# A change to a kernel

A Trainium2 kernel in Tile for eight cores. Each change is traced through the code before it is run; then its result is given, and at the end why.

## The inputs

From the reference program:

~~~python
kernel_name = 'mk_flamingo_gated_d2_seqx_r8_4fc3f5'
~~~

The reference program's inputs, by name, type and shape, before any split over the cores:

~~~text
x: bfloat16 [16, 128, 128]
ctx_1024: bfloat16 [16, 120, 128]
g_xattn: bfloat16 [2]
g_ffn: bfloat16 [2]
L0_xattn_Wq: bfloat16 [128, 128]
L0_xattn_bq: bfloat16 [128]
L0_xattn_Wk: bfloat16 [128, 128]
L0_xattn_bk: bfloat16 [128]
L0_xattn_Wv: bfloat16 [128, 128]
L0_xattn_bv: bfloat16 [128]
L0_xattn_Wo: bfloat16 [128, 128]
L0_xattn_bo: bfloat16 [128]
L0_ffn_norm_scale: bfloat16 [128]
L0_ffn_wg: bfloat16 [128, 16]
L0_ffn_bg: bfloat16 [16]
L0_ffn_w1: bfloat16 [16, 128, 256]
L0_ffn_b1: bfloat16 [16, 256]
L0_ffn_w2: bfloat16 [16, 128, 128]
L0_ffn_b2: bfloat16 [16, 128]
L1_xattn_Wq: bfloat16 [128, 128]
L1_xattn_bq: bfloat16 [128]
L1_xattn_Wk: bfloat16 [128, 128]
L1_xattn_bk: bfloat16 [128]
L1_xattn_Wv: bfloat16 [128, 128]
L1_xattn_bv: bfloat16 [128]
L1_ffn_W_exp: bfloat16 [128, 512]
L1_ffn_b_exp: bfloat16 [512]
L1_ffn_up_weights: bfloat16 [9, 256, 2, 2]
L1_ffn_up_bias: bfloat16 [512]
L1_ffn_down_weights: bfloat16 [9, 256, 2, 2]
L1_ffn_W_con: bfloat16 [512, 128]
L1_ffn_b_con: bfloat16 [128]
L1_ffn_down_bias: bfloat16 [128]
~~~

## The kernel

This version passes the check below.

~~~python
import math
import numpy as np
import ml_dtypes
import concourse.bass as bass
from concourse import mybir
ACTF = mybir.ActivationFunctionType
ALU = mybir.AluOpType
AX = mybir.AxisListType
F32 = mybir.dt.float32
BF16 = mybir.dt.bfloat16
CORES = ("core_a", "core_b", "hbm")
S, M, D, E = 128, 120, 128, 16
EPS = 1e-5
BIG = 3.0e38
def input_shard_spec():
    return {"x": (CORES, None, None), "ctx_1024": (CORES, None, None)}
C_ID = 0
C_MASK = 128
C_EROW = 132
C_N = 136
def _consts():
    c = np.zeros((128, C_N), np.float32)
    p = np.arange(128)
    c[p, C_ID + p] = 1
    for i in range(4):
        c[:, C_MASK + i] = (p % 32) // 8 == i
        c[:, C_EROW + i] = p % 32 == i
    return c.astype(ml_dtypes.bfloat16)
def _sel():
    z = np.zeros((128, 18, 128), np.float32)
    p = np.arange(128)
    for k in range(7):
        lo = 2 ** k
        n, c = p // (2 * lo), p // lo % 2
        if k < 4:
            z[n[c == 0], 2 * k, p[c == 0]] = 1
            z[n[c == 1], 2 * k + 1, p[c == 1]] = 1
        else:
            z[c * 2 ** (6 - k) + n, 4 + k, p] = 1
        z[2 * (p % lo) + c, 11 + k, p] = 1
    return z.reshape(128, 18 * 128).astype(ml_dtypes.bfloat16)
def kernel(tc, ins, outs):
    nc = tc.nc
    out = outs[0]
    cst = nc.inline_tensor(_consts(), name="ctab")
    csel = nc.inline_tensor(_sel(), name="ctab2")
    kclamp = 1.702 * 7.0 / (1.0 + math.exp(-1.702 * 7.0))
    with (
        tc.manual_schedule(),
        tc.tile_pool(name="w", bufs=1) as w,
        tc.tile_pool(name="a", bufs=1) as a,
        tc.tile_pool(name="ps", bufs=1, space=bass.MemoryType.PSUM) as ps,
    ):
        def prep(shape=(128, 512), dt=F32, tag="prep"):
            return ps.tile(list(shape), dt, name=tag, bufs=2 if tag in ("big0", "big1") else 1)
        def small(b, shape=(128, 512), dt=F32):
            return ps.tile(list(shape), dt, name=f"small{b}", bufs=1)
        def big(b, shape=(128, 512)):
            return ps.tile(list(shape), F32, name=f"big{b}", bufs=2)
        def sb(b, shape, dt, name, bufs=1):
            return a.tile(list(shape), dt, name=f"{name}_{b}", bufs=bufs)
        def tile(name, shape, dt=BF16):
            return w.tile(list(shape), dt, name=name)
        def load(t, src, eng=nc.sync):
            eng.dma_start(out=t, in_=src)
        row = lambda n: ins[n].rearrange("(r d) -> r d", d=128)
        colv = lambda n: ins[n].rearrange("(r p) -> p r", p=128)
        x_in = tile("x_in", [128, 2, 128])
        ct = tile("ct", [128, C_N])
        wk, wq, wv, wo = [tile(n, [128, 128]) for n in ("wk", "wq", "wv", "wo")]
        ctx = tile("ctx", [128, 2, 128])
        cols = tile("cols", [128, 14])
        brow = tile("brow", [1, 3, 128])
        gat = tile("gat", [128, 4])
        wg = tile("wg", [128, 16])
        bg = tile("bg", [128, 16])
        w1 = tile("w1", [128, E, 256])
        w2 = tile("w2", [128, E, 128])
        b2 = tile("b2", [16, 128])
        zs = tile("zs", [128, 18, 128])
        ut = tile("ut", [64, 16 * 127])
        dt_ = tile("dt_", [128, 1016])
        uv = tile("uv", [128, 2, 2, 4])
        dv = tile("dv", [128, 2, 2, 4])
        wexp = tile("wexp", [128, 512])
        wcon = tile("wcon", [128, 4, 128])
        wq1, wk1, wv1 = [tile(n, [128, 128]) for n in ("wq1", "wk1", "wv1")]
        brow2 = tile("brow2", [2, 128])
        upw = ins["L1_ffn_up_weights"].rearrange("k q a b -> k (q a b)")
        dnw = ins["L1_ffn_down_weights"].rearrange("k q a b -> k (q a b)")
        uoff = [16 * (2 ** k - 1) for k in range(7)]
        doff = [sum(2 ** (9 - q) for q in range(k)) for k in range(7)]
        w1d = ins["L0_ffn_w1"].rearrange("e h d -> h e d")
        ones = tile("ones", [128, 128])
        nc.vector.memset(ones[:], 1.0)
        hot = tile("hot", [128, 512])
        nc.gpsimd.memset(hot[:], 1.0)
        def heat(n, cols=512, tag="spare"):
            heater = prep((128, 512), F32, tag)
            for _ in range(n):
                nc.tensor.matmul(heater[:, 0:cols], hot[:, 0:128], hot[:, 0:cols], start=True, stop=True)
        load(x_in[:], ins["x"].rearrange("b s d -> s b d"))
        load(ct[:], cst[:, :])
        load(wk[:], ins["L0_xattn_Wk"][:, :])
        load(ctx[:M], ins["ctx_1024"].rearrange("b s d -> s b d"))
        load(wq[:], ins["L0_xattn_Wq"][:, :])
        load(cols[:, 1:2], colv("L0_xattn_bk"))
        load(cols[:, 0:1], colv("L0_xattn_bq"))
        load(wv[:], ins["L0_xattn_Wv"][:, :])
        load(wo[:], ins["L0_xattn_Wo"][:, :])
        load(wk1[:], ins["L1_xattn_Wk"][:, :])
        load(wq1[:], ins["L1_xattn_Wq"][:, :])
        load(cols[:, 4:5], colv("L1_xattn_bk"))
        load(cols[:, 3:4], colv("L1_xattn_bq"))
        load(gat[:, 0:2], ins["g_xattn"].rearrange("(a e) -> a e", a=1).broadcast_to([128, 2]))
        load(gat[:, 2:4], ins["g_ffn"].rearrange("(a e) -> a e", a=1).broadcast_to([128, 2]))
        load(cols[:, 13:14], colv("L0_xattn_bv"))
        load(brow[:, 1], row("L0_xattn_bo"))
        load(wv1[:], ins["L1_xattn_Wv"][:, :])
        load(brow[:, 2], row("L1_xattn_bv"))
        for t in range(2):
            load(uv[:, t], upw[7 + t].rearrange("(n o f) -> o n f", n=2, f=4))
        for t in range(2):
            load(dv[:, t], dnw[7 + t].rearrange("(n o f) -> o n f", n=2, f=4))
        zsd = csel[:, :].rearrange("p (z q) -> p z q", q=128)
        def up_load(k, eng):
            f = 4 * 2 ** k
            nn = 2 ** (6 - k)
            for c in range(2 if k >= 4 else 1):
                load(ut[c * nn:c * nn + nn, uoff[k]:uoff[k] + 4 * f].rearrange("n (j f) -> n j f", j=4)[:, :, 0:f - c],
                     upw[k].rearrange("(j n f) -> n j f", j=4, f=f)[:, :, c:f], eng)
        load(cols[:, 2:3], colv("L0_ffn_norm_scale"))
        b1z = tile("b1z", [128, 256])
        nc.vector.memset(b1z[:], 0.0)
        for c in range(2):
            load(b1z[64 * c:64 * c + 16], ins["L0_ffn_b1"][:, :])
        load(wg[:], ins["L0_ffn_wg"][:, :])
        load(bg[:], ins["L0_ffn_bg"].rearrange("(a e) -> a e", a=1).broadcast_to([128, 16]))
        load(w1[:, 0:4], w1d[:, 0:4])
        load(wexp[:], ins["L1_ffn_W_exp"][:, :])
        load(w1[:, 4:10], w1d[:, 4:10])
        load(zs[0:64, 0:11], zsd[0:64, 0:11])
        for k in (0, 1, 4, 5):
            up_load(k, nc.sync)
        load(w1[:, 10:16], w1d[:, 10:16])
        load(b2[:], ins["L0_ffn_b2"][:, :])
        load(w2[:], ins["L0_ffn_w2"].rearrange("e h d -> h e d"))
        def down_load(k, eng):
            r = 2 ** k
            nn = 2 ** (8 - k)
            load(dt_[0:2 * r, doff[k]:doff[k] + 2 * nn].rearrange("r (n f) -> r n f", n=nn),
                 dnw[k].rearrange("(n r f) -> r n f", n=nn, f=2), eng)
        load(zs[:, 11:18], zsd[:, 11:18])
        for k in range(7):
            down_load(k, nc.sync)
        def late_loads():
            load(cols[:, 9:13], colv("L1_ffn_b_exp"))
            load(wcon[:], ins["L1_ffn_W_con"].rearrange("(j o) d -> o j d", j=4))
            load(cols[:, 5:9], colv("L1_ffn_up_bias"))
            load(brow2[0:1], row("L1_ffn_b_con"))
            load(brow2[1:2], row("L1_ffn_down_bias"))
        mhalf = tile("mhalf", [128, 2], F32)
        nc.vector.memset(mhalf[:], -0.5)
        epsv = tile("epsv", [128, 2], F32)
        nc.vector.memset(epsv[:, 0:1], EPS)
        nc.vector.memset(epsv[:, 1:2], EPS * EPS / (1.0 + EPS))
        onef = tile("onef", [128, 1], F32)
        nc.vector.memset(onef[:], 1.0)
        warm = tile("warm", [128, 4], F32)
        nc.scalar.activation(warm[:, 0:1], mhalf[:, 0:1], ACTF.Exp)
        negm = [[tile(f"negm{b}{h}", [128, 4, 32]) for h in range(2)] for b in range(2)]
        lpad = [tile(f"lpad{b}", [128, 20], F32) for b in range(2)]
        vaug = [tile(f"vaug{b}", [128, E, 9]) for b in range(2)]
        for b in range(2):
            for h in range(2):
                nc.gpsimd.memset(negm[b][h][:], 0.0)
            nc.gpsimd.memset(vaug[b][:], 1.0)
            nc.gpsimd.memset(lpad[b][:], BIG)
        for k in (6, 3):
            up_load(k, nc.gpsimd)
        def transpose(outp, in_, k=128):
            nc.tensor.transpose(outp, in_, ct[:k, C_ID:C_ID + k])
        def ln_stats(b, xt, tag, n=1):
            st = sb(b, [128, 6], F32, "st" + tag)
            mv = sb(b, [128, 2], F32, "mv" + tag)
            v = sb(b, [128, n], F32, "v" + tag)
            nc.vector.bn_stats(st[:], xt)
            nc.vector.bn_aggr(mv[:], st[:])
            nc.vector.tensor_tensor(v[:], mv[:, 1:2].broadcast_to([128, n]), epsv[:, 0:n], ALU.add)
            return mv, v
        def rpow(b, v, tag, n=1):
            r = sb(b, [128, n], F32, "r" + tag)
            nc.gpsimd.tensor_tensor(r[:], v[:], mhalf[:, 0:n], ALU.pow)
            return r
        def center(b, xt, mv, r, tag):
            xn = sb(b, [128, 128], BF16, "xn" + tag)
            nc.vector.tensor_scalar(xn[:], xt, mv[:, 0:1], r, op0=ALU.subtract, op1=ALU.mult)
            return xn
        def tsmall(b, t):
            p = small(b, (128, 128), BF16)
            transpose(p[:], t[:])
            return p
        x1, base, x2, x3 = [None] * 2, [None] * 2, [None] * 2, [None] * 2
        wT = tile("wT", [128, 4, 128])
        vec = tile("vec", [128, 4], F32)
        ctxT = tile("ctxT", [128, 2, M])
        kbd = [tile(f"kbd{b}", [128, 4, M]) for b in range(2)]
        tg = tile("tg", [128, 4], F32)
        mask = ct[:, C_MASK:C_MASK + 4].unsqueeze(2).broadcast_to([128, 4, M])
        mv, v, r1, xn1, xnT, qT = [None] * 2, [None] * 2, [None] * 2, [None] * 2, [None] * 2, [None] * 2
        for b in range(2):
            mv[b], v[b] = ln_stats(b, x_in[:, b], "1")
            r1[b] = rpow(b, v[b], "1")
        heat(6, 512)
        pw = prep((128, 128), BF16)
        transpose(pw[:], wk[:])
        nc.vector.tensor_copy(wT[:, 0], pw[:])
        for b in range(2):
            xn1[b] = center(b, x_in[:, b], mv[b], r1[b][:], "1")
        pc = prep((128, 2, 128), BF16, "big1")
        for b in range(2):
            nc.tensor.transpose(pc[:, b, 0:M], ctx[:M, b], ct[:M, C_ID:C_ID + M])
        nc.scalar.copy(ctxT[:], pc[:, :, 0:M])
        p = tsmall(0, xn1[0])
        xnT[0] = sb(0, [128, 128], BF16, "xnT")
        nc.scalar.copy(xnT[0][:], p[:])
        pw = prep((128, 128), BF16)
        transpose(pw[:], wq[:])
        nc.scalar.copy(wT[:, 1], pw[:])
        pk = prep((128, 2, M), F32, "big1")
        nc.tensor.matmul(pk[:], wT[:, 0], ctxT[:], start=True, stop=True)
        p = tsmall(1, xn1[1])
        xnT[1] = sb(1, [128, 128], BF16, "xnT")
        nc.scalar.copy(xnT[1][:], p[:])
        nc.vector.tensor_copy(vec[:, 0:2], cols[:, 0:2])
        nc.vector.tensor_scalar(vec[:, 3:4], cols[:, 0:1], 8.0 ** -0.5, None, op0=ALU.mult)
        nc.vector.scalar_tensor_tensor(kbd[0][:], pk[:, 0].unsqueeze(1).broadcast_to([128, 4, M]), vec[:, 1:2], mask,
                                       op0=ALU.add, op1=ALU.mult)
        kT1 = tile("kT1", [128, M])
        def query_mm(b):
            pq = small(b, (128, 128))
            nc.tensor.matmul(pq[:], wT[:, 1], xnT[b][:], start=True, stop=True)
            return pq
        def query(b, pq):
            qT[b] = sb(b, [128, 128], BF16, "qT")
            if b == 0:
                nc.scalar.activation(qT[b][:], pq[:], ACTF.Identity, bias=vec[:, 3:4], scale=8.0 ** -0.5)
            else:
                nc.vector.tensor_scalar(qT[b][:], pq[:], vec[:, 0:1], 8.0 ** -0.5, op0=ALU.add, op1=ALU.mult)
        def keys1():
            nc.scalar.activation(kT1[:], pk[:, 1], ACTF.Identity, bias=vec[:, 1:2])
            up_load(2, nc.gpsimd)
            nc.gpsimd.tensor_tensor(kbd[1][:], kT1[:].unsqueeze(1).broadcast_to([128, 4, M]), mask, ALU.mult)
        def max_mm(b, j, tag):
            rr = slice(32 * j, 32 * j + 32)
            s1 = prep((128, 4, M), F32, tag)
            nc.tensor.matmul(s1[:].rearrange("p i k -> p (i k)"), qT[b][rr], kbd[b][rr].rearrange("p i k -> p (i k)"),
                             start=True, stop=True)
            return s1
        def max_red(b, j, s1):
            nc.vector.tensor_reduce(negm[b][j // 2][:, j, 0:4], s1[:], axis=AX.X, op=ALU.max, negate=True)
        nT, pT = [None] * 2, [None] * 2
        def max_t(b, h):
            pn = small(0, (128, 128), BF16)
            transpose(pn[:], negm[b][h][:].rearrange("p j c -> p (j c)"))
            return pn
        def max_c(b, h, pn, eng):
            if h == 0:
                nT[b] = sb(b, [128, 128], BF16, "nT")
                pT[b] = sb(b, [128, 4, 4, 128], BF16, "pT")
            rr = slice(64 * h, 64 * h + 64)
            (nc.scalar.copy if eng else nc.vector.tensor_copy)(nT[b][rr], pn[rr])
        def heat_in(t, n, cols=512):
            for _ in range(n):
                nc.tensor.matmul(t[:, 0:cols], hot[:, 0:128], hot[:, 0:cols], start=True, stop=True)
        def prob_t(tags, n):
            s2 = [prep((128, 512), F32, t) for t in tags]
            heat_in(s2[0], n)
            return s2
        def prob_mm(b, js, s2):
            for i in range(4):
                for j, s in zip(js, s2):
                    rr = slice(32 * j, 32 * j + 32)
                    o = s[:M, i * 128:i * 128 + 128]
                    nc.tensor.matmul(o, kbd[b][rr, i], qT[b][rr], start=True, stop=False)
                    nc.tensor.matmul(o, ct[rr, C_EROW + i:C_EROW + i + 1].broadcast_to([32, M]), nT[b][rr],
                                     start=False, stop=True)
        def prob_exp(b, j, s):
            nc.scalar.activation(pT[b][:M, j].rearrange("p i q -> p (i q)"), s[:M], ACTF.Exp)
        po = [None] * 2
        def pv_mm(b, hs):
            if hs[0] == 0:
                po[b] = prep((128, E, 9), F32, ("prep", "spare")[b])
            for h in hs:
                nc.tensor.matmul(po[b][:, h], pT[b][:M, h // 4, h % 4], vaug[b][:M, h], start=True, stop=True)
        obs = [None] * 2
        def attn_o(b):
            rec = sb(b, [128, E], F32, "rec")
            nc.vector.reciprocal(rec[:], po[b][:, :, 8])
            ob = obs[b] = sb(b, [128, E, 8], BF16, "ob")
            nc.vector.tensor_tensor(ob[:], po[b][:, :, 0:8], rec[:].unsqueeze(2).broadcast_to([128, E, 8]), ALU.mult)
        def attn_w1(b):
            pot = small(b, (128, 128), BF16)
            transpose(pot[:], obs[b][:].rearrange("p h d -> p (h d)"))
            return pot
        def attn_b(b, px):
            nc.tensor.matmul(px[:, 0:128], cols[:, 13:14].broadcast_to([128, 128]), wT[:, 3], start=True, stop=False)
            nc.tensor.matmul(px[:, 0:128], ones[0:1, 0:128], brow[:, 1], start=False, stop=False)
        def attn_w2(b, pot, px):
            oT = sb(b, [128, 128], BF16, "oT")
            nc.vector.tensor_copy(oT[:], pot[:])
            nc.tensor.matmul(px[:, 0:128], oT[:], wT[:, 3], start=False, stop=True)
        def attn_x(b, px):
            x1[b] = tile(f"x1_{b}", [128, 128], F32)
            nc.vector.scalar_tensor_tensor(x1[b][:], px[:, 0:128], tg[:, 0:1], x_in[:, b], op0=ALU.mult, op1=ALU.add)
        ident4 = ct[:, C_ID:C_ID + 128].unsqueeze(1).broadcast_to([128, 4, 128])
        cu = tile("cu", [128, 2, 2, 2, 2])
        cd = tile("cd", [128, 2, 2, 2, 2])
        dgu = tile("dgu", [128, 4, 4, 128])
        dgd = tile("dgd", [128, 4, 4, 128])
        def diag_u(j, eng):
            eng.tensor_tensor(dgu[:, j], ident4,
                              cu[:, j // 2, j % 2].rearrange("p a b -> p (a b)").unsqueeze(2).broadcast_to([128, 4, 128]),
                              ALU.mult)
        def diag_d(i, eng):
            eng.tensor_tensor(dgd[:, i], ident4,
                              cd[:, i // 2, i % 2].rearrange("p a b -> p (a b)").unsqueeze(2).broadcast_to([128, 4, 128]),
                              ALU.mult)
        def coef_up():
            for j1 in range(2):
                for j0 in range(2):
                    nc.gpsimd.tensor_tensor(
                        cu[:, j1, j0],
                        uv[:, 1].rearrange("p i0 (i1 c) -> p c i1 i0", c=2)[:, j1],
                        uv[:, 0].rearrange("p n (i0 c) -> p n c i0", c=2)[:, j1, j0].unsqueeze(1).broadcast_to([128, 2, 2]),
                        ALU.mult)
        fu = [None, None]
        fuo = [8 * (2 ** k - 1) for k in range(7)]
        fus = tile("fus", [128, 1016])
        def sel_up(ks):
            if ks[0] == 0:
                fu[0], fu[1] = bank((128, 504)), bank()
            for k in ks:
                nn, lo = 2 ** (6 - k), 2 ** k
                dst = fu[1][:, 0:512] if k == 6 else fu[0][:, fuo[k]:fuo[k] + 8 * lo]
                if k >= 4:
                    src = ut[0:2 * nn, uoff[k]:uoff[k] + 16 * lo].rearrange("n (j r w c) -> n c j w r", j=4, w=2, c=2)
                    nc.tensor.matmul(dst.rearrange("p (j w r) -> p j w r", j=4, w=2), zs[0:2 * nn, 4 + k], src[:, 0],
                                     start=True, stop=True)
                    continue
                src = ut[0:nn, uoff[k]:uoff[k] + 16 * lo].rearrange("n (j r w c) -> n c j w r", j=4, w=2, c=2)
                for c in range(2):
                    nc.tensor.matmul(dst.rearrange("p (j w r) -> p j w r", j=4, w=2), zs[0:nn, 2 * k + c], src[:, c],
                                     start=(c == 0), stop=(c == 1))
        xn2T = [tile(f"xn2T{b}", [128, 128]) for b in range(2)]
        gT = [tile(f"gT{b}", [16, 128]) for b in range(2)]
        gbc = [tile(f"gbc{b}", [128, E, 128]) for b in range(2)]
        mv2, r2 = [None] * 2, [None] * 2
        b2s = tile("b2s", [16, 128])
        def moe_const():
            nc.vector.tensor_scalar(vec[:, 2:3], cols[:, 2:3], (1.0 + EPS) ** -0.5, None, op0=ALU.mult)
            nc.vector.tensor_scalar(tgs[:], tg[:, 2:3], gscale, None, op0=ALU.mult)
            b1o = b1z[64:80, 1:256:2]
            nc.vector.tensor_scalar(b1o, b1o, 1.0, None, op0=ALU.add)
        v2s = [None] * 2
        def ln2_ops(b):
            st = sb(b, [128, 6], F32, "st2")
            mv2[b] = sb(b, [128, 2], F32, "mv2")
            v2 = v2s[b] = sb(b, [128, 2], F32, "v2")
            r2[b] = sb(b, [128, 2], F32, "r2")
            nc.vector.bn_stats(st[:], x1[b][:])
            yield
            nc.vector.bn_aggr(mv2[b][:], st[:])
            yield
            nc.vector.tensor_tensor(v2[:], mv2[b][:, 1:2].broadcast_to([128, 2]), epsv[:], ALU.add)
            nc.gpsimd.tensor_tensor(r2[b][:, 1:2], v2[:, 1:2], mhalf[:, 0:1], ALU.pow)
        def ln2_a(b):
            for _ in ln2_ops(b):
                pass
            return v2s[b]
        def ln2_p(b, v2):
            nc.gpsimd.tensor_tensor(r2[b][:, 0:1], v2[:, 0:1], mhalf[:, 0:1], ALU.pow)
        def ln2_b(b):
            xn = center(b, x1[b][:], mv2[b], r2[b][:, 1:2], "2")
            return tsmall(b, xn)
        def ln2_c(b, p, eng):
            if eng:
                nc.scalar.activation(xn2T[b][:], p[:], ACTF.Copy, scale=vec[:, 2:3])
            else:
                nc.vector.tensor_scalar(xn2T[b][:], p[:], vec[:, 2:3], None, op0=ALU.mult)
        nmx, sel, th = [None] * 2, [None] * 2, [None] * 2
        def router_l(b):
            pl = small(b, (128, 16))
            nc.tensor.matmul(pl[:], xn2T[b][:], wg[:], start=True, stop=True)
            return pl
        mx = [None] * 2
        def router_a(b, pl):
            lp = lpad[b]
            nc.vector.tensor_tensor(lp[:, 0:16], pl[:], bg[:], ALU.add)
            yield
            mx[b] = sb(b, [128, 8], F32, "mx")
            nc.vector.max(mx[b][:], lp[:])
            yield
            nmx[b] = sb(b, [128, 1], F32, "nmx")
            nc.vector.tensor_scalar(nmx[b][:], mx[b][:, 4:5], -0.5, None, op0=ALU.mult)
        def router_s(b):
            lp = lpad[b]
            rep = sb(b, [128, 20], F32, "rep")
            nc.vector.match_replace(rep[:], mx[b][:], lp[:], -BIG)
            sel[b] = sb(b, [128, 16], F32, "sel")
            nc.vector.tensor_tensor(sel[b][:], rep[:, 0:16], lp[:, 0:16], ALU.not_equal)
        def router_t(b):
            th[b] = sb(b, [128, 16], F32, "th")
            nc.scalar.activation(th[b][:], lpad[b][:, 0:16], ACTF.Tanh, bias=nmx[b][:], scale=0.5)
        def router_c(b, pg):
            nc.vector.tensor_copy(gT[b][:], pg[:])
            e0, n = 8 * b, 16 - 8 * b
            gscr = nc.dram_tensor(f"gscr{b}", [n, 128], BF16)
            nc.sync.dma_start(out=gscr[:, :], in_=gT[b][e0:16])
            if b == 0:
                late_loads()
            nc.sync.dma_start(out=gbc[b][:, e0:16],
                              in_=gscr[:, :].rearrange("(a e) t -> a e t", a=1).broadcast_to([128, n, 128]))
        def gate_bc(b, q):
            gp = bank((128, 4, 128))
            for ei in range(4):
                e = 4 * q + ei
                nc.tensor.matmul(gp[:, ei], gbs[b][:, e:e + 1].broadcast_to([128, 128]), ct[:, C_ID:C_ID + 128],
                                 start=True, stop=True)
            return gp
        def gate_cp(b, q, gp):
            nc.scalar.copy(gbc[b][:, 4 * q:4 * q + 4], gp[:])
        def ffn_base(b):
            ln2_p(b, v2s[b])
            k = sb(b, [128, 3], F32, "bk")
            nc.gpsimd.tensor_tensor(k[:, 0:1], r2[b][:, 0:1], tg[:, 2:3], ALU.mult)
            nc.gpsimd.tensor_tensor(k[:, 1:2], k[:, 0:1], onef[:], ALU.add)
            nc.gpsimd.tensor_tensor(k[:, 2:3], k[:, 0:1], mv2[b][:, 0:1], ALU.mult)
            base[b] = tile(f"base{b}", [128, 128], F32)
            nc.gpsimd.tensor_scalar(base[b][:], x1[b][:], k[:, 1:2], k[:, 2:3], op0=ALU.mult, op1=ALU.subtract)
        py, vs = [None] * 2, [[None] * 4 for _ in range(2)]
        hs, sas, ubs = {}, {}, {}
        cycle = ["big1", "big1", "spare", "prep", "big0", "big0"]
        turn = [0]
        def bank(shape=(128, 512), dt=F32):
            turn[0] += 1
            return prep(shape, dt, cycle[(turn[0] - 1) % 6])
        def h_bias(b, q):
            hs[b, q] = [bank(), bank()]
            for c, h in enumerate(hs[b, q]):
                o = C_ID + 64 * c + 4 * q
                nc.tensor.matmul(h[:], b1z[64 * c:64 * c + 64, c:256:2],
                                 ct[64 * c:64 * c + 64, o:o + 4].unsqueeze(2).broadcast_to([64, 4, 128]),
                                 start=True, stop=False)
        def h_mm(b, q, c):
            for ei in range(4):
                nc.tensor.matmul(hs[b, q][c][:, ei * 128:ei * 128 + 128], w1[:, 4 * q + ei, c:256:2], xn2T[b][:],
                                 start=False, stop=(ei == 3))
        def h_all(b, q):
            h_bias(b, q)
            for c in range(2):
                h_mm(b, q, c)
        lscale = kclamp / 8.0
        gscale = 1.0 / (1.702 * lscale)
        tgs = tile("tgs", [128, 1], F32)
        def silu(b, q):
            sas[b, q] = sb(b, [128, 2, 512], BF16, "sa", 4)
            nc.scalar.activation(sas[b, q][:, 0], hs[b, q][0][:], ACTF.Silu, scale=1.702)
        def lin(b, q):
            nc.scalar.activation(sas[b, q][:, 1], hs[b, q][1][:], ACTF.Copy, scale=lscale)
        def glu_ops(b, q):
            cl = sb(b, [128, 2, 512], BF16, "cl", 2)
            nc.vector.tensor_scalar(cl[:], sas[b, q][:], -6.0 * lscale, kclamp, op0=ALU.max, op1=ALU.min)
            yield
            yield
            vs[b][q] = sb(b, [128, 512], BF16, "v", 4)
            nc.vector.tensor_tensor(vs[b][q][:], cl[:, 0], cl[:, 1], ALU.mult)
        def glu(b, q):
            for _ in glu_ops(b, q):
                pass
        def moe_y0(b):
            py[b] = small(b, (128, 128))
            nc.tensor.matmul(py[b][:], gT[b][:], b2s[:], start=True, stop=False)
        ss = {}
        def moe_s(b, q, eng=nc.vector):
            ss[b, q] = sb(b, [128, 512], BF16, "s", 4)
            eng.tensor_tensor(ss[b, q][:], vs[b][q][:], gbc[b][:, 4 * q:4 * q + 4].rearrange("p e t -> p (e t)"), ALU.mult)
        def moe_y(b, q, last=False):
            for ei in range(4):
                nc.tensor.matmul(py[b][:], ss[b, q][:, ei * 128:ei * 128 + 128], w2[:, 4 * q + ei],
                                 start=False, stop=(last and ei == 3))
        def moe_x(b):
            x2[b] = tile(f"x2_{b}", [128, 128])
            nc.vector.scalar_tensor_tensor(x2[b][:], py[b][:], tgs[:], base[b][:], op0=ALU.mult, op1=ALU.add)
        gcur = [None]
        def path_up(ks):
            for k in ks:
                lo = 2 ** k
                t = tile(f"g{k}", [128, 4, 2, lo])
                g = fus[:, 0:8].rearrange("p (j l) -> p j l", j=4) if k == 1 else gcur[0]
                nc.gpsimd.tensor_tensor(
                    t[:], fus[:, fuo[k]:fuo[k] + 8 * lo].rearrange("p (j w l) -> p j w l", j=4, w=2),
                    g.unsqueeze(2).broadcast_to([128, 4, 2, lo]), ALU.mult)
                gcur[0] = t[:].rearrange("p j w l -> p j (w l)")
        gbs = [None] * 2
        def router_ops(b):
            dn = sb(b, [128, 16], F32, "dn")
            nc.vector.tensor_scalar(dn[:], th[b][:], -1.0, 1.0, op0=ALU.mult, op1=ALU.add)
            nu = sb(b, [128, 16], F32, "nu")
            nc.vector.scalar_tensor_tensor(nu[:], th[b][:], 1.0, sel[b][:], op0=ALU.add, op1=ALU.mult)
            rd = sb(b, [128, 16], F32, "rd")
            nc.vector.reciprocal(rd[:], dn[:])
            yield
            gs = sb(b, [128, 16], F32, "gs")
            sm = sb(b, [128, 1], F32, "sm")
            nc.vector.scalar_tensor_tensor(gs[:], nu[:], 1.0, rd[:], op0=ALU.mult, op1=ALU.mult, accum_out=sm[:])
            yield
            rs = sb(b, [128, 1], F32, "rs")
            nc.vector.reciprocal(rs[:], sm[:])
            yield
            gbs[b] = sb(b, [128, 16], BF16, "gb")
            nc.vector.tensor_scalar(gbs[b][:], gs[:], rs[:], None, op0=ALU.mult)
        def weave(*gens):
            gens = list(gens)
            while gens:
                for g in list(gens):
                    if next(g, gens) is gens:
                        gens.remove(g)
        def router_b2(b):
            pg = small(b, (16, 128), BF16)
            transpose(pg[:], gbs[b][:])
            return pg
        def h_group(b, q):
            h_all(b, q)
            silu(b, q)
            lin(b, q)
        k1 = tile("k1", [128, 2, M])
        cq = tile("cq", [128, 2, M], F32)
        wqc = tile("wqc", [128, 128])
        wqm = tile("wqm", [128, 1], F32)
        wqj = tile("wqj", [128, 128])
        v1 = tile("v1", [128, 2, 128])
        AT = tile("AT", [128, 128])
        kq = tile("kq", [128, 1], F32)
        kqb = tile("kqb", [128, 1])
        wv1T = tile("wv1T", [128, 128])
        def l1_center():
            nc.scalar.activation(wqj[:], wq1[:], ACTF.Copy, scale=-1.0 / 128, accum_out=wqm[:])
            nc.scalar.activation(wqc[:], wq1[:], ACTF.Identity, bias=wqm[:])
        def l1_kv_mm():
            ps_ = small(1, (128, 132))
            pa, pb = ps_[:, 0:128], ps_[:, 128:132]
            nc.tensor.matmul(pa, wk1[:], wqc[:], start=True, stop=True)
            nc.tensor.matmul(pb[:, 0:1], wqc[:], cols[:, 4:5], start=True, stop=True)
            nc.tensor.matmul(pb[:, 1:2], wk1[:], cols[:, 3:4], start=True, stop=True)
            return pa, pb
        def l1_kv_cp(p, part):
            pa, pb = p
            if part == 0:
                nc.vector.tensor_copy(AT[:], pa)
                return
            if part == 2:
                nc.vector.tensor_copy(wv1T[:], wvt[0][:])
                return
            nc.vector.tensor_copy(kq[:], pb[:, 0:1])
            nc.vector.tensor_copy(kqb[:], pb[:, 1:2])
        wvt = []
        def l1_kv_t():
            pvt = small(0, (128, 128), BF16)
            transpose(pvt[:], wv1[:])
            wvt.append(pvt)
        def l1_k_mm():
            pk1 = prep((128, 2, 256), F32, "big0")
            nc.tensor.matmul(pk1[:, 0, 0:2 * M], AT[:], ctxT[:].rearrange("p b k -> p (b k)"), start=True, stop=True)
            nc.tensor.matmul(pk1[:, 1, 0:2 * M], kqb[:].broadcast_to([128, 128]),
                             ctxT[:].rearrange("p b k -> p (b k)"), start=True, stop=True)
            nc.scalar.activation(k1[:].rearrange("p b k -> p (b k)"), pk1[:, 0, 0:2 * M], ACTF.Identity, bias=kq[:])
            nc.scalar.copy(cq[:].rearrange("p b k -> p (b k)"), pk1[:, 1, 0:2 * M])
        def l1_v_mm():
            pv1 = prep((128, 2, 128), F32, "big0")
            for b in range(2):
                nc.tensor.matmul(pv1[:M, b], ones[0:1, 0:M], brow[:, 2], start=True, stop=False)
                nc.tensor.matmul(pv1[:M, b], ctxT[:, b], wv1T[:], start=False, stop=True)
            return pv1
        fds = tile("fds", [128, 1016])
        fdo = [sum(2 ** (9 - q) for q in range(k)) for k in range(7)]
        def sel_down():
            fd = [bank((128, 512)), bank((128, 504))]
            for k in range(7):
                r, nn = 2 ** k, 2 ** (8 - k)
                dst = fd[0][:, 0:512] if k == 0 else fd[1][:, fdo[k] - 512:fdo[k] - 512 + 2 * nn]
                nc.tensor.matmul(dst, zs[0:2 * r, 11 + k], dt_[0:2 * r, doff[k]:doff[k] + 2 * nn], start=True, stop=True)
            return fd
        hcur = [fds[:, fdo[6]:fdo[6] + 8]]
        def path_down(ks):
            for k in ks:
                nn = 2 ** (8 - k)
                t = tile(f"h{k}", [128, nn, 2])
                nc.gpsimd.tensor_tensor(
                    t[:], fds[:, fdo[k]:fdo[k] + 2 * nn].rearrange("p (n c) -> p n c", c=2),
                    hcur[0].unsqueeze(2).broadcast_to([128, nn, 2]), ALU.mult)
                hcur[0] = t[:].rearrange("p n c -> p (n c)")
        def coef_down():
            d7 = dv[:, 0].rearrange("p n (w c) -> p w n c", w=2)
            d8 = dv[:, 1].rearrange("p n (w c) -> p w n c", w=2)
            for i1 in range(2):
                nc.gpsimd.tensor_tensor(cd[:, i1], d7, d8[:, i1].unsqueeze(3).broadcast_to([128, 2, 2, 2]), ALU.mult)
        wup = tile("wup", [128, 4, 128])
        wdn = tile("wdn", [128, 4, 128])
        ubias = tile("ubias", [128, 4])
        wexpT = tile("wexpT", [128, 4, 128])
        PT = tile("PT", [128, 4, 128])
        wc = tile("wc", [128, 4, 128])
        gb_ = tile("gb_", [128, 4], F32)
        pet = [None]
        def fold_up_t_mm():
            pe = pet[0] = prep((128, 4, 128), BF16, "prep")
            for j in range(4):
                transpose(pe[:, j], wexp[:, j * 128:j * 128 + 128])
        def fold_up_a():
            pp_ = bank((128, 4, 128))
            pgb = bank((128, 4))
            for j in range(4):
                nc.tensor.matmul(pp_[:, j], gcur[0][:, j], wexpT[:, j], start=True, stop=True)
                nc.tensor.matmul(pgb[:, j:j + 1], gcur[0][:, j], cols[:, 9 + j:10 + j], start=True, stop=True)
            return pp_, pgb
        def fold_up_b(js):
            if js[0] == 0:
                pwu[0] = bank()
            for j in js:
                nc.tensor.matmul(pwu[0][:], PT[:, j], dgu[:, j].rearrange("p i o -> p (i o)"),
                                 start=(j == 0), stop=(j == 3))
        def fold_up_c():
            tb = tile("tb", [128, 4, 4], F32)
            nc.gpsimd.tensor_tensor(tb[:], cu[:].rearrange("p a b c d -> p (c d) (a b)"),
                                    gb_[:].unsqueeze(1).broadcast_to([128, 4, 4]), ALU.mult)
            t1 = tile("tb1", [128, 4, 2], F32)
            nc.gpsimd.tensor_tensor(t1[:], tb[:, :, 0:2], tb[:, :, 2:4], ALU.add)
            t2 = tile("tb2", [128, 4], F32)
            nc.gpsimd.tensor_tensor(t2[:], t1[:, :, 0], t1[:, :, 1], ALU.add)
            nc.gpsimd.tensor_tensor(ubias[:], t2[:], cols[:, 5:9], ALU.add)
        pwc, pwu = [None], [None]
        def fold_down_a(js):
            if js[0] == 0:
                pwc[0] = prep((128, 4, 128), F32, 'big1')
            for j in js:
                for i in range(4):
                    nc.tensor.matmul(pwc[0][:, j], dgd[:, i, j], wcon[:, i], start=(i == 0), stop=(i == 3))
        def fold_down_b():
            pwd = bank((128, 4, 128))
            h = hcur[0].rearrange("p (j i) -> p j i", j=4)
            for j in range(4):
                nc.tensor.matmul(pwd[:, j], h[:, j], wc[:, j], start=True, stop=True)
            return pwd
        B2 = range(2)
        st3 = [None] * 2
        psc, pr, ssum = [None] * 2, [None] * 2, [None] * 2
        st4 = [None] * 2
        def l1_scores(b, xT):
            psc[b] = small(b, (128, M))
            nc.tensor.matmul(psc[b][:], xT[:], k1[:, b], start=True, stop=True)
        def l1_xT(b, p):
            xT = sb(b, [128, 128], BF16, "xT3")
            nc.vector.tensor_copy(xT[:], p[:])
            return xT
        def l1_stats(b):
            st = sb(b, [128, 6], F32, "st3")
            nc.vector.bn_stats(st[:], x2[b][:])
            yield
            mv = sb(b, [128, 2], F32, "mv3")
            nc.vector.bn_aggr(mv[:], st[:])
            yield
            vs3[b] = mv
        vs3 = [None] * 2
        def l1_r(b):
            ln = sb(b, [128, 1], F32, "ln3")
            nc.scalar.activation(ln[:], vs3[b][:, 1:2], ACTF.Ln, bias=epsv[:, 0:1])
            st3[b] = sb(b, [128, 1], F32, "r3")
            nc.scalar.activation(st3[b][:], ln[:], ACTF.Exp, scale=-0.5)
        scr, nm1 = [None] * 2, [None] * 2
        def l1_sc(b):
            scr[b] = sb(b, [128, M], F32, "scr")
            nc.vector.scalar_tensor_tensor(scr[b][:], psc[b][:], st3[b][:], cq[:, b], op0=ALU.mult, op1=ALU.add)
            yield
            nm1[b] = sb(b, [128, 1], F32, "nm")
            nc.vector.tensor_reduce(nm1[b][:], scr[b][:], axis=AX.X, op=ALU.max, negate=True)
        def l1_exp(b):
            pr[b] = sb(b, [128, M], BF16, "pr")
            ssum[b] = sb(b, [128, 1], F32, "ssum")
            nc.scalar.activation(pr[b][:], scr[b][:], ACTF.Exp, bias=nm1[b][:], accum_out=ssum[b][:])
        def l1_out_t(b):
            pp = small(b, (128, 128), BF16)
            transpose(pp[:M], pr[b][:])
            return pp
        prT, rg1 = [None] * 2, [None] * 2
        def l1_prT(b, pp):
            prT[b] = sb(b, [128, 128], BF16, "prT")
            nc.vector.tensor_copy(prT[b][:M], pp[:M])
        def l1_rg(b):
            rg1[b] = sb(b, [128, 1], F32, "rg")
            nc.vector.reciprocal(rg1[b][:], ssum[b][:])
        def l1_out_mm(b):
            pos = small(b, (128, 128))
            nc.tensor.matmul(pos[:], prT[b][:M], v1[:M, b], start=True, stop=True)
            return pos
        mv4, v4 = [None] * 2, [None] * 2
        def l1_x(b, pos):
            x3[b] = tile(f"x3_{b}", [128, 128], F32)
            nc.vector.scalar_tensor_tensor(x3[b][:], pos[:], rg1[b][:], x2[b][:], op0=ALU.mult, op1=ALU.add)
            yield
            st = sb(b, [128, 6], F32, "st4")
            nc.vector.bn_stats(st[:], x3[b][:])
            yield
            mv4[b] = sb(b, [128, 2], F32, "mv4")
            nc.vector.bn_aggr(mv4[b][:], st[:])
            yield
            v4[b] = sb(b, [128, 1], F32, "v4")
            nc.vector.tensor_tensor(v4[b][:], mv4[b][:, 1:2], epsv[:, 0:1], ALU.add)
        def l1_r4(b):
            st4[b] = rpow(b, v4[b], "4")
        every = [tile(f"every{b}", [128, 8, 128]) for b in B2]
        mine = [tile(f"mine{b}", [128, 128]) for b in B2]
        ubT = tile("ubT", [128, 128])
        nc.gpsimd.memset(ubT[:], 0.0)
        ph, gl = [None] * 2, [None] * 2
        def ffn_bias():
            pu = bank((4, 128), BF16)
            transpose(pu[:], ubias[:])
            return pu
        def ffn_up0(b):
            ph[b] = bank()
            nc.tensor.matmul(ph[b][:], ubT[:], ct[:, C_ID:C_ID + 4].unsqueeze(2).broadcast_to([128, 4, 128]),
                             start=True, stop=False)
        def ffn_n(b):
            return center(b, x3[b][:], mv4[b], st4[b][:], "4")
        def ffn_xT(b, p):
            xT = sb(b, [128, 128], BF16, "xT4")
            nc.vector.tensor_copy(xT[:], p[:])
            return xT
        def ffn_up(b, xT):
            for i in range(4):
                nc.tensor.matmul(ph[b][:, i * 128:i * 128 + 128], wup[:, i], xT[:], start=False, stop=(i == 3))
        def ffn_gelu(b):
            gl[b] = sb(b, [128, 4, 128], BF16, "gl")
            nc.scalar.activation(gl[b][:].rearrange("p i t -> p (i t)"), ph[b][:], ACTF.Gelu)
        def ffn_down_mm(b):
            pf = small(b, (128, 128))
            nc.tensor.matmul(pf[:], ones[0:2, 0:128], brow2[:], start=True, stop=False)
            for i in range(4):
                nc.tensor.matmul(pf[:], gl[b][:, i], wdn[:, i], start=False, stop=(i == 3))
            return pf
        def ffn_down_x(b, pf):
            nc.vector.scalar_tensor_tensor(mine[b][:], pf[:], tg[:, 3:4], x3[b][:], op0=ALU.mult, op1=ALU.add)
        pq0 = query_mm(0)
        query(0, pq0)
        pq1 = query_mm(1)
        keys1()
        query(1, pq1)
        s = {}
        for j, t in enumerate(("big0", "big0", "big1", "big1")):
            s[0, j] = max_mm(0, j, t)
        max_red(0, 0, s[0, 0])
        max_red(0, 1, s[0, 1])
        pw = prep((128, 2, 128), BF16)
        transpose(pw[:, 0], wv[:])
        transpose(pw[:, 1], wo[:])
        nc.scalar.copy(wT[:, 2:4], pw[:])
        heat(2, 512, "small1")
        s[1, 0] = max_mm(1, 0, "big0")
        pv = small(1, (128, 2, 128))
        for b in range(2):
            nc.tensor.matmul(pv[:M, b], ctxT[:, b], wT[:, 2], start=True, stop=True)
        l1_center()
        pn = max_t(0, 0)
        max_c(0, 0, pn, 1)
        max_red(0, 2, s[0, 2])
        e0 = prob_t(("spare", "prep"), 1)
        s[1, 1] = max_mm(1, 1, "big0")
        for b in range(2):
            nc.scalar.copy(vaug[b][:M, :, 0:8], pv[:M, b].rearrange("p (h d) -> p h d", d=8))
        nc.scalar.activation(tg[:], gat[:], ACTF.Tanh)
        prob_mm(0, (0, 1), e0)
        max_red(0, 3, s[0, 3])
        s[1, 2] = max_mm(1, 2, "big1")
        prob_exp(0, 0, e0[0])
        max_red(1, 0, s[1, 0])
        pn = max_t(0, 1)
        s[1, 3] = max_mm(1, 3, "big1")
        e0 += prob_t(("small1", "big0"), 1)
        max_c(0, 1, pn, 1)
        prob_exp(0, 1, e0[1])
        prob_mm(0, (2, 3), e0[2:])
        max_red(1, 1, s[1, 1])
        pn = max_t(1, 0)
        e1 = prob_t(("spare", "big0"), 1)
        heat_in(e1[0], 1, 256)
        max_red(1, 2, s[1, 2])
        max_c(1, 0, pn, 0)
        prob_exp(0, 2, e0[2])
        prob_mm(1, (0, 1), e1)
        max_red(1, 3, s[1, 3])
        prob_exp(0, 3, e0[3])
        pn = max_t(1, 1)
        e1 += prob_t(("big1", "big1"), 1)
        max_c(1, 1, pn, 0)
        prob_exp(1, 0, e1[0])
        pv_mm(0, range(16))
        prob_exp(1, 1, e1[1])
        prob_mm(1, (2, 3), e1[2:])
        attn_o(0)
        px0 = prep((128, 512), F32, "big0")
        pot0 = attn_w1(0)
        prob_exp(1, 2, e1[2])
        prob_exp(1, 3, e1[3])
        attn_b(0, px0)
        pa = l1_kv_mm()
        attn_w2(0, pot0, px0)
        nc.scalar.activation(warm[:, 1:2], mhalf[:, 0:1], ACTF.Silu)
        attn_x(0, px0)
        l1_kv_t()
        heat(3, 512, "prep")
        coef_up()
        for j in range(4):
            diag_u(j, nc.gpsimd)
        coef_down()
        v20 = ln2_ops(0)
        next(v20)
        l1_kv_cp(pa, 0)
        next(v20)
        l1_kv_cp(pa, 1)
        next(v20, 0)
        l1_kv_cp(pa, 2)
        l1_k_mm()
        heat(1, 256, "prep")
        pv_mm(1, range(16))
        diag_d(0, nc.gpsimd)
        moe_const()
        turn[0] = 0
        fold_up_t_mm()
        nc.scalar.copy(wexpT[:], pet[0][:])
        px1 = prep((128, 512), F32, "big0")
        attn_b(1, px1)
        p = ln2_b(0)
        h_bias(0, 0)
        attn_o(1)
        ln2_c(0, p, 0)
        diag_d(1, nc.gpsimd)
        diag_d(2, nc.gpsimd)
        pot1 = attn_w1(1)
        h_mm(0, 0, 0)
        silu(0, 0)
        h_mm(0, 0, 1)
        lin(0, 0)
        pl0 = router_l(0)
        attn_w2(1, pot1, px1)
        pv1 = l1_v_mm()
        attn_x(1, px1)
        weave(router_a(0, pl0), ln2_ops(1))
        nc.scalar.activation(v1[:M], pv1[:M], ACTF.Copy, scale=tg[:M, 1:2])
        router_t(0)
        router_s(0)
        h_group(0, 1)
        sel_up(range(6))
        g = router_ops(0)
        next(g)
        p = ln2_b(1)
        ln2_c(1, p, 1)
        nc.scalar.copy(fus[:, 0:504], fu[0][:])
        ffn_base(0)
        diag_d(3, nc.gpsimd)
        weave(g, glu_ops(0, 0))
        nc.vector.tensor_scalar(b2s[:], b2[:], 1.0 / gscale, None, op0=ALU.mult)
        h_bias(0, 2)
        h_mm(0, 2, 0)
        pg0 = router_b2(0)
        h_mm(0, 2, 1)
        pl1 = router_l(1)
        sel_up((6,))
        silu(0, 2)
        lin(0, 2)
        router_c(0, pg0)
        weave(router_a(1, pl1))
        nc.scalar.copy(fus[:, 504:1016], fu[1][:])
        router_t(1)
        router_s(1)
        path_up(range(1, 7))
        h_group(0, 3)
        weave(router_ops(1), glu_ops(0, 1))
        h_group(1, 0)
        glu(0, 2)
        h_bias(1, 1)
        pg1 = router_b2(1)
        h_mm(1, 1, 0)
        h_mm(1, 1, 1)
        router_c(1, pg1)
        ffn_base(1)
        glu(0, 3)
        silu(1, 1)
        lin(1, 1)
        glu(1, 0)
        h_group(1, 2)
        glu(1, 1)
        h_group(1, 3)
        moe_s(0, 1, nc.gpsimd)
        moe_s(0, 0, nc.gpsimd)
        gp0 = gate_bc(1, 0)
        gp1 = gate_bc(1, 1)
        glu(1, 2)
        gate_cp(1, 0, gp0)
        gate_cp(1, 1, gp1)
        fd = sel_down()
        nc.scalar.copy(fds[:, 512:1016], fd[1][:])
        nc.scalar.copy(fds[:, 0:512], fd[0][:])
        glu(1, 3)
        pp_, pgb = fold_up_a()
        nc.scalar.copy(gb_[:], pgb[:])
        nc.scalar.copy(PT[:], pp_[:])
        nc.scalar.preload_act_table_set("natural_log_exp_and_others")
        moe_y0(0)
        moe_y(0, 1)
        moe_y0(1)
        fold_down_a((0,))
        for q in (2, 3):
            moe_s(0, q)
            moe_y(0, q)
        moe_s(1, 0)
        moe_y(0, 0, True)
        moe_s(1, 1)
        path_down((5, 4, 3, 2, 1))
        moe_s(1, 2)
        moe_y(1, 0)
        moe_x(0)
        moe_s(1, 3)
        moe_y(1, 1)
        g = l1_stats(0)
        moe_y(1, 2)
        p = tsmall(0, x2[0])
        fold_down_a((1,))
        next(g)
        next(g)
        xT0 = l1_xT(0, p)
        next(g, 0)
        moe_y(1, 3, True)
        path_down((0,))
        l1_r(0)
        l1_scores(0, xT0)
        moe_x(1)
        fold_down_a((2, 3))
        p = tsmall(1, x2[1])
        nc.scalar.copy(wc[:], pwc[0][:])
        g = l1_stats(1)
        next(g)
        g0 = l1_sc(0)
        next(g0)
        next(g)
        weave(g0)
        xT1 = l1_xT(1, p)
        l1_scores(1, xT1)
        next(g, 0)
        l1_r(1)
        l1_exp(0)
        fold_up_b((0, 1))
        fold_up_b((2, 3))
        pwd = fold_down_b()
        fold_up_c()
        weave(l1_sc(1))
        l1_exp(1)
        nc.scalar.copy(wup[:].rearrange("p j o -> p (j o)"), pwu[0][:])
        nc.scalar.copy(wdn[:], pwd[:])
        heat(1, 512, cycle[turn[0] % 6])
        pp0 = l1_out_t(0)
        heat(1, 256, cycle[turn[0] % 6])
        l1_prT(0, pp0)
        l1_rg(0)
        pos0 = l1_out_mm(0)
        pp1 = l1_out_t(1)
        pu = ffn_bias()
        heat(1, 512, cycle[turn[0] % 6])
        g0 = l1_x(0, pos0)
        next(g0)
        l1_prT(1, pp1)
        l1_rg(1)
        pos1 = l1_out_mm(1)
        next(g0)
        nc.scalar.copy(ubT[0:4], pu[:])
        nc.scalar.activation(warm[:, 3:4], mhalf[:, 0:1], ACTF.Gelu)
        next(g0)
        g = l1_x(1, pos1)
        next(g)
        weave(g0)
        l1_r4(0)
        ffn_up0(0)
        ffn_up0(1)
        heat(1, 512, cycle[turn[0] % 6])
        next(g)
        next(g)
        weave(g)
        l1_r4(1)
        heat(1, 512, cycle[turn[0] % 6])
        xn40 = ffn_n(0)
        p = tsmall(0, xn40)
        heat(1, 256, cycle[turn[0] % 6])
        xT0 = ffn_xT(0, p)
        ffn_up(0, xT0)
        ffn_gelu(0)
        xn41 = ffn_n(1)
        p = tsmall(1, xn41)
        xT1 = ffn_xT(1, p)
        heat(1, 256, cycle[turn[0] % 6])
        ffn_up(1, xT1)
        ffn_gelu(1)
        pf0 = ffn_down_mm(0)
        ffn_down_x(0, pf0)
        pf1 = ffn_down_mm(1)
        ffn_down_x(1, pf1)
        od = out.rearrange("(r t) (u v) d -> t r u (v d)", t=2, v=8)
        with tc.collective(replica_groups=[list(range(8))], shared_outs=[every[0][:], every[1][:]], sems=2) as cc:
            incs = []
            for b in B2:
                incs.append(cc.remote_dma_broadcast_einops(every[b][:], mine[b][:], remote_sem=cc.sems[b],
                                                           repeat="R (u v) f -> S (R u) v f", sizes={"v": 8}))
            for b in B2:
                cc.wait_inc(cc.sems[b], incs[b], acquire=[every[b][:]])
        for b in B2:
            nc.sync.dma_start(out=od[b], in_=every[b][:].rearrange("p v d -> p (v d)"))
~~~

## The check

Each version is built for the chip and then run in the instruction-level simulator with its race detector on. The run must end, and the outputs must be finite and agree with the reference within bounds. A version can fail by a data race, a semaphore race, a deadlock, NaN or inf, wrong values, a read of memory that it has not written, or a refusal by the build. The simulator fills memory that was never written with NaN and refuses most reads of bytes that still belong to an earlier tile. Tile gives a tile its slot at its first write; tiles of one tag take their slots in the order in which the code first writes them, while other ready work may be reordered; a deadlock over slots is found when the kernel is built.

## Change 1, to the kernel above

~~~diff
--- before.py
+++ after.py
@@ -935,19 +935,19 @@
         g = l1_stats(0)
         moe_y(1, 2)
         p = tsmall(0, x2[0])
-        fold_down_a((1,))
+        moe_y(1, 3, True)
         next(g)
         next(g)
         xT0 = l1_xT(0, p)
         next(g, 0)
-        moe_y(1, 3, True)
         path_down((0,))
+        fold_up_c()
         l1_r(0)
+        fold_down_a((1,))
         l1_scores(0, xT0)
         moe_x(1)
         fold_down_a((2, 3))
         p = tsmall(1, x2[1])
-        nc.scalar.copy(wc[:], pwc[0][:])
         g = l1_stats(1)
         next(g)
         g0 = l1_sc(0)
@@ -960,30 +960,28 @@
         l1_r(1)
         l1_exp(0)
         fold_up_b((0, 1))
+        pp0 = l1_out_t(0)
         fold_up_b((2, 3))
-        pwd = fold_down_b()
-        fold_up_c()
         weave(l1_sc(1))
         l1_exp(1)
-        nc.scalar.copy(wup[:].rearrange("p j o -> p (j o)"), pwu[0][:])
-        nc.scalar.copy(wdn[:], pwd[:])
-        heat(1, 512, cycle[turn[0] % 6])
-        pp0 = l1_out_t(0)
-        heat(1, 256, cycle[turn[0] % 6])
+        pu = ffn_bias()
         l1_prT(0, pp0)
         l1_rg(0)
+        nc.scalar.copy(ubT[0:4], pu[:])
+        nc.scalar.copy(wup[:].rearrange("p j o -> p (j o)"), pwu[0][:])
         pos0 = l1_out_mm(0)
         pp1 = l1_out_t(1)
-        pu = ffn_bias()
-        heat(1, 512, cycle[turn[0] % 6])
+        nc.scalar.copy(wc[:], pwc[0][:])
         g0 = l1_x(0, pos0)
         next(g0)
         l1_prT(1, pp1)
         l1_rg(1)
+        heat(1, 256, cycle[turn[0] % 6])
         pos1 = l1_out_mm(1)
+        nc.scalar.activation(warm[:, 3:4], mhalf[:, 0:1], ACTF.Gelu)
         next(g0)
-        nc.scalar.copy(ubT[0:4], pu[:])
-        nc.scalar.activation(warm[:, 3:4], mhalf[:, 0:1], ACTF.Gelu)
+        pwd = fold_down_b()
+        nc.scalar.copy(wdn[:], pwd[:])
         next(g0)
         g = l1_x(1, pos1)
         next(g)
~~~

### Trace

1. Hunks in order.
 - Hunk 1: `moe_y(1, 3, True)` rises above the two `next(g)`. `fold_up_c()` comes forward to after `path_down((0,))`. `fold_down_a((1,))` slides after `l1_r(0)`. The `wc` copy out of `pwc[0]` (tag big1) leaves this place.
 - Hunk 2: `pp0 = l1_out_t(0)` (small0) sits between the two `fold_up_b` calls. `fold_down_b()`, the old `fold_up_c()`, the early `wup`/`wdn` copies and two heats go. `ffn_bias()` rises to just after `l1_exp(1)`. The `ubT` copy, then the `wup` copy, follow `l1_rg(0)`. The `wc` copy lands after `l1_out_t(1)`.
 - Still hunk 2: one 256-column heat moves, the Gelu warm moves, and `fold_down_b()` with the `wdn` copy comes after the second `next(g0)`.

2. `moe_y(1, 3, True)`: it reads `ss[1, 3]`, written by `moe_s(1, 3)` above, and ends the `py[1]` group in small1 before `moe_x(1)`. The transpose of `x2[0]` uses small0, whose earlier tile `py[0]` was read by `moe_x(0)`. No conflict arises.

3. `fold_up_c()`: does it read anything not yet written? It takes `cu` (from `coef_up`), `gb_` (from `nc.scalar.copy(gb_[:], pgb[:])`, earlier) and `cols[:, 5:9]` (from `late_loads`). It is all GpSimd on SBUF, so no PSUM operand appears. The later reader of `ubias`, `ffn_bias`, remains behind it.

4. `fold_down_a((1,))` and `((2, 3))` write disjoint column blocks of `pwc`, one closed group at a time. `dgd` and `wcon` are written long before. The `wc` copy still follows all of them in code.

5. `l1_out_t(0)` takes small0 after `psc[0]`, whose only reader is `l1_sc(0)`, already emitted, and reads `pr[0]` from `l1_exp(0)`. `l1_scores(1)` is in small1. It closes by tag.

6. `ffn_bias` opens `pu = bank((4, 128), BF16)`. Which tag does it get now? `bank` takes `cycle[(turn[0] - 1) % 6]`, and `turn[0] = 0` precedes `h_bias(0, 0)`. Count of draws:
 - (0,0): 1, 2; (0,1): 3, 4; `sel_up` with `ks[0] == 0`: 5, 6.
 - (0,2): 7, 8; (0,3): 9, 10; (1,0): 11, 12; (1,1): 13, 14; (1,2): 15, 16; (1,3): 17, 18.
 - `gate_bc` twice: 19, 20 (big1, big1); `sel_down`: 21, 22 (spare, prep); `fold_up_a`: 23, 24 (big0, big0).
 - `fold_up_b((0, 1))` draws `pwu`: 25, index 0, big1.
 `heat` reads `turn[0]` without raising it. Before the change, draw 26 was `pwd` (big1) and `pu` was draw 27 (spare). Now `pu` is draw 26, index 1, big1.

7. Who holds the two big1 slots then? `gp0` and `gp1` are finished by the `gate_cp` calls. `pwc` (`prep(..., 'big1')`) takes one slot, and `pwu` takes the other. The only reader of `pwc` is `nc.scalar.copy(wc[:], pwc[0][:])`; the only reader of `pwu` is the `wup` copy. Both slots are therefore occupied until one of these ScalarE copies has run.

8. ScalarE order after the change is: `l1_exp(1)`, `nc.scalar.copy(ubT[0:4], pu[:])`, the `wup` copy, then the `wc` copy. The `ubT` copy needs the transpose into `pu`. That transpose is the first write of `pu` and needs a big1 slot. The slot comes free only from the `wup` or `wc` copy, both behind the `ubT` copy on the same engine. The PSUM page of the Trainium skill calls ScalarE's queue strict FIFO, so neither can overtake once queued. The circle is: `ubT` copy, transpose into `pu`, slot of `pwc` or `pwu`, copy behind `ubT`.

9. Could the builder put the `wup` or `wc` copy ahead? Both sources are complete by then, so a free reordering would escape. The body runs under `tc.manual_schedule()`, and its order is hand-laid: for instance the old `wc` copy stood ahead of draw 26, which needed that same slot. Its exact policy is not printed; kept order is the reading used here.

10. The rest: the heat after `pu` would use index 2, spare; `pwd`, draw 27, also spare, after a heater with no reader; `ffn_up0` draws prep and big0, whose earlier tiles are read. `wc` is written before `fold_down_b`, `wdn` before `ffn_down_mm`, `ubT` before `ffn_up0`. None adds a fault.

11. Weighing: the one fault is the slot circle of steps 6 to 8, caused by `pu` inheriting a big1 draw while `pwc` and `pwu` are unread. With code order kept on ScalarE it is certain, and it should be found when the kernel is built, ahead of any numerical result. The forecast is a deadlock.

Verdict before the run: it deadlocks (chance of passing: 5 in 100).

### Result

The version deadlocked.

~~~text
concourse.bass_interp.DeadlockException: Deadlock detected!
Tile big1_1036 (needed by I-1037, InstMatmult from kernel.py::182) is waiting for a slot of tag 'big1' (without tag= or offset=, a tile's tag is its name) of pool 'ps' (bufs=2); all of that tag's slots are held by big1_1022, big1_907.
If the tiles on a line above must be live at the same time, raise bufs= for their tag or give some of them another tag.
Core 0, ins I-1042, InstTensorCopy from kernel.py::970 deadlocked waiting for instruction I-1037, InstMatmult from kernel.py::182 to complete in instruction I-1042
Core 0, ins I-1043, InstTensorCopy from kernel.py::971 deadlocked waiting for instruction I-1042, InstTensorCopy from kernel.py::970 to start in instruction I-1043
Core 0, ins I-1045, InstMatmult from kernel.py::704 deadlocked waiting for instruction I-1037, InstMatmult from kernel.py::182 to start in instruction I-1045
Core 0, ins I-1047, InstMatmult from kernel.py::182 deadlocked waiting for instruction I-1045, InstMatmult from kernel.py::704 to start in instruction I-1047
Core 0, ins I-1048, InstTensorCopy from kernel.py::974 deadlocked waiting for instruction I-1043, InstTensorCopy from kernel.py::971 to start in instruction I-1048
Core 0, ins I-1050, InstTensorScalarPtr from kernel.py::709 deadlocked waiting for instruction I-1045, InstMatmult from kernel.py::704 to complete in instruction I-1050
Core 0, ins I-1052, InstTensorCopy from kernel.py::698 deadlocked waiting for instruction I-1047, InstMatmult from kernel.py::182 to complete in instruction I-1052
Core 0, ins I-1052, InstTensorCopy from kernel.py::698 deadlocked waiting for instruction I-1050, InstTensorScalarPtr from kernel.py::709 to start in instruction I-1052
Core 0, ins I-1054, InstReciprocal from kernel.py::701 deadlocked waiting for instruction I-1052, InstTensorCopy from kernel.py::698 to start in instruction I-1054
Core 0, ins I-1056, InstMatmult from kernel.py::101 deadlocked waiting for i
~~~

## Trying a fix

Steps 6 to 8 found this circle: big1_1036 is `pu`, first written by I-1037; big1_907 and big1_1022 are `pwc` and `pwu`; I-1042, I-1043 and I-1048 are the `ubT`, `wup` and `wc` copies. The repair can free one slot before `pu`; `pwu` is already complete there.

~~~diff
--- before.py
+++ after.py
@@ -965,9 +965,9 @@
         weave(l1_sc(1))
         l1_exp(1)
+        nc.scalar.copy(wup[:].rearrange("p j o -> p (j o)"), pwu[0][:])
         pu = ffn_bias()
         l1_prT(0, pp0)
         l1_rg(0)
         nc.scalar.copy(ubT[0:4], pu[:])
-        nc.scalar.copy(wup[:].rearrange("p j o -> p (j o)"), pwu[0][:])
         pos0 = l1_out_mm(0)
         pp1 = l1_out_t(1)
~~~

The `wup` copy needs only the finished `fold_up_b` matmuls, so it frees `pwu`'s slot for `pu` before ScalarE reaches the `ubT` copy. `pwc` keeps the other slot until its later copy. The draw count is unchanged: `pwd` takes spare, `ph[0]` prep and `ph[1]` big0, with the heaters in the second big0 slot. No new space is used. A second circle hidden by the first is the remaining risk, and none appears in the recount. Chance of passing: 93 in 100.

The patched version passed the check.

The run confirms that one big1 slot freed ahead of `pu` ends the deadlock and that no second fault hid behind it; the patched version was not run on a chip. One heater, the one ahead of `pos1`, is on spare before `pwd`, not in a big0 slot. The patch cures the fault. It gives up one part of the change: `ubT` is again copied after `wup` on ScalarE. Moving the `wc` copy ahead of `ffn_bias()` instead would free the other slot, which no run tested.

## Why change 1 failed

The deciding rule, from the message and the code: when all slots of a tag are held, a new tile of that tag gets one only once a holder is released, and ScalarE instructions keep code order under `tc.manual_schedule()` here. Before the change three things protected these lines: the `wc` copy stood ahead of the 26th draw, the `wup` copy stood ahead of `ffn_bias()`, and `pu` was the 27th draw, on spare.

On a chip. The build stops while the instructions are being ordered, so no program exists and nothing reaches a chip.

The trace in hindsight. Steps 6 to 8 decided the verdict, and they hold. Step 9 took kept order as a reading, since the ordering policy is not printed. The message bears it out, because each later ScalarE copy waits for the one before it to start. The patched version passed with only the place of the `wup` copy changed, which agrees with the trace's naming no second fault. Which held tile is `pwc` and which is `pwu` remains an inference from the names with numbers, though no other unread big1 tile exists at that point.

To carry over. When calls that draw from a rotating list of PSUM tags are reordered, recount every later draw. For each new tile, check that some holder of its tag can be released without waiting for the new tile's first write, whether through data or through the order kept on any engine. Where the freeing reader and the new tile's reader share an engine whose code order is kept, as here, and no other slot of the tag can come free, the freeing reader must come first.
